# Cross-attention and a top-4 mixture of experts with a shared expert

A Trainium2 kernel in raw Bass, and a series of changes to it. Each change is traced through the code, then its result is given.

The kernel runs attention and routing over 16 blocks of 256 tokens, scatters the normalized rows into per-expert regions of `sent`, and then processes 136 tiles of 128 rows as 68 pairs. For each pair PE transposes the rows, multiplies by gate and up weights, transposes the activations into `act_banks[pair % 2]` and multiplies by down weights; ACT applies Silu, the DVE multiplies and copies banks out, and GpSimd scatters the results to `returned`. The shared expert works on eight groups of 512 tokens, `EARLY` of them ahead of the expert loop and the rest from `BEHIND` on after it. All eight PSUM banks are reused under several names, for example `b_s` as `gate_banks[1]` and as `act_banks[1]`. Every order between engines comes from explicit semaphore counts such as `act_et_psum`, `act_et_ready`, `down_ready` and `shared_added`.

## The inputs

The reference program's inputs, by name, type and shape:

~~~text
x: float32 [64, 64, 256]
ctx_2048: float32 [64, 64, 256]
mask_BxSx4224_bf0: bool [64, 64, 528]
L0_xattn_wq: float32 [256, 256]
L0_xattn_wk: float32 [256, 256]
L0_xattn_wv: float32 [256, 256]
L0_xattn_wo: float32 [256, 256]
L0_ffn_router_weight: float32 [32, 256]
L0_ffn_w_gate: float32 [32, 256, 96]
L0_ffn_w_up: float32 [32, 256, 96]
L0_ffn_w_down: float32 [32, 96, 256]
L0_ffn_sw_gate: float32 [256, 512]
L0_ffn_sw_up: float32 [256, 512]
L0_ffn_sw_down: float32 [512, 256]
L0_ffn_sgate_w: float32 [256, 1]
~~~

## The kernel

This version passes the check below. Parts that the changes do not touch are left out, as marked.

~~~python
from contextlib import ExitStack
import numpy as np
import concourse.bass as bass
from concourse import mybir
ALU = mybir.AluOpType
ACT = mybir.ActivationFunctionType
AXIS = mybir.AxisListType
F32 = mybir.dt.float32
F32R = mybir.dt.float32r
BF16 = mybir.dt.bfloat16
F16 = mybir.dt.float16
I32 = mybir.dt.int32
U32 = mybir.dt.uint32
P = 128
D = 256
DC = D // P
SEQ = 64
EXPERTS = 32
TOP = 4
F = 96
FS = 512
QUARTER = 32
EPS = 1e-5
SCALE = 1.0 / 16.0
ROW = D + 2 * TOP
RING = 6
BLOCK_SCATTERS = 2 * TOP
def build_xattn_moe(nc, x, ctx, ctx_t, wq_t, wk_t, wv_t, wo_t, router_t, w_gate_up, w_down,
                    sw_gate_up, sw_down, sent, returned, out):
    tokens = x.shape[0]
    tiles = tokens // P
    blocks = tiles // 2
    slot_tiles = (tokens * TOP + QUARTER * EXPERTS) // P
    whole_tiles = (tokens * TOP - (P - QUARTER) * EXPERTS) // P
    mixed_tiles = slot_tiles - whole_tiles
    columns = whole_tiles + 4 * mixed_tiles
    pairs = slot_tiles // 2
    groups = tokens // 512
    GT = 4
    FB = FS // P
    EARLY = 4
    SENT_A_STEP = 7
    HEADS = 4
    DOWNS = 4
    YR = 4
    FIRST_MIXED = 3
    LEAD = 2 * FIRST_MIXED
    assert blocks >= RING and pairs % 4 == 0 and tokens * TOP == tiles * P * TOP
    assert whole_tiles == LEAD + 3 * mixed_tiles + 2 and EARLY * 512 >= 4 * 2 * DC * F
    x_v = x.rearrange("(t p) d -> p t d", p=P)
    ctx_v = ctx.rearrange("(q k) d -> k q d", k=SEQ)
    ctx_t_v = ctx_t.rearrange("(c p) t -> p c t", p=P)
    out_v = out.rearrange("(t p) d -> p t d", p=P)
    sent_head = sent[0:EXPERTS * tokens].rearrange("(e r) w -> r e w", r=tokens)[0:P]
    returned_v = returned[P * slot_tiles:P * slot_tiles + tokens * TOP].rearrange("(t p k) d -> p t k d", p=P, k=TOP)
    with ExitStack() as stack:
        def sb(name, shape, dt=F32):
            return stack.enter_context(nc.sbuf_tensor(name, shape, dt))
        def sem(name):
            return stack.enter_context(nc.semaphore(name))
        def under(*parts):
            with ExitStack() as passing:
                return [passing.enter_context(nc.sbuf_tensor(name, [P, words], dt))
                        for name, words, dt in parts]
        def by_chunk(which, n=0):
            return which[:, n * DC * D:(n + 1) * DC * D].rearrange("p (c e) -> p c e", c=DC)
        def by_tile(which, n=0):
            return which[:, n * 2 * D:(n + 1) * 2 * D].rearrange("p (j d) -> p j d", j=2)
        resid = sb("resid", [P, tiles, D])
        hnt = sb("hnt", [P, DC, tokens])
# ... lines 71 to 165 left out
        last_c = sb("last_c", [EXPERTS, 2])
        ends_c = sb("ends_c", [EXPERTS, 2])
        starts_c = sb("starts_c", [EXPERTS, 2])
        shift_c = sb("shift_c", [EXPERTS, 2])
        meant = sb("meant", [P, 4, TOP])
        meant_no = sb("meant_no", [P, 4, TOP])
        back_to = sb("back_to", [P, 4])
        back = sb("back", [P, slot_tiles], I32)
        psum = [stack.enter_context(nc.psum_tensor(f"bank{i}", [P, 512], F32)) for i in range(8)]
        b_t, b_q, b_k, b_v, b_s, b_p, b_o, b_y = psum
        scores = b_s[:, 0:256].rearrange("p (j s k) -> p j s k", j=2, s=2)
        logit_view = b_p[:, 256:256 + 2 * (EXPERTS + 1)].rearrange("p (j e) -> p j e", j=2)
        pos_bank = b_p[:, 324:324 + 2 * EXPERTS]
        pos_view = pos_bank.rearrange("p (j e) -> p j e", j=2)
        count_view = b_p[0:EXPERTS, 400:401]
        ends_view = b_p[0:EXPERTS, 404:406]
        total_view = b_p[0:EXPERTS, 408:409]
        from_view, new_view = b_p[:, 0:columns], b_p[:, columns:2 * columns]
        gt_banks = (b_t, b_p)
        gu_views = [bank[:, 0:4 * F].rearrange("p (s f) -> p s f", s=2) for bank in (b_q, b_o)]
        down_banks = (b_k, b_y)
        act_banks = (b_v, b_s)
        gate_banks, up_banks, sum_banks = (b_q, b_s), (b_v, b_k), (b_y, b_o)
        S = {n: sem(n) for n in (
            "consts", "dve_consts", "no_rows", "shared_w", "expert_w", "down_w",
            "x_stats", "x_moments", "x_var", "rstd_ready", "xn_ready", "xnt_psum", "xnt_ready", "xnt_lo_ready",
            "w_hi_ready", "w_lo_ready",
            "q_psum", "qt_ready", "k_psum", "kt_ready", "v_psum", "v_ready",
            "scores_psum", "negmax_ready", "probs_ready", "probst_psum", "probst_ready",
            "o_psum", "o_ready", "ot_psum", "ot_ready", "ot_lo_ready", "y_psum", "rinv_ready", "attended",
            "h_stats_s", "h_moments_s", "h_var_s", "hn_ready", "hnt_psum", "hnt_ready",
            "logits_psum", "logits_ready", "numbered", "named_ready", "breath", "top_val_ready", "top_idx_ready",
            "onehot_ready", "chosen_ready", "taken_ready", "pos_psum", "pos_read", "slot_ready",
            "count_psum", "ends_psum", "table_psum", "route_dve", "route_act", "tables_ready",
            "gt_psum", "gt_ready", "gu_psum", "gate_e_ready", "act_e_ready",
            "act_et_psum", "act_et_ready", "down_psum", "down_ready",
            "gu_copied", "rounded", "dn_copied_act", "dn_copied_dve",
            "meant_ready", "meant_no_ready", "back_to_ready", "back_ready",
            "sg_psum", "su_psum", "silu_ready", "shared_act", "shared_psum", "unit_psum", "shared_added",
            "pick_step", "out_done")}
        w_in = [sem(f"{w}_in") for w in ("wq", "wk", "wv", "wo", "router")]
        x_in = [sem(f"x_in{u}") for u in range(2)]
        ctx_in = [sem(f"ctx_in{u}") for u in range(2)]
        ctxt_in = [sem(f"ctxt_in{u}") for u in range(2)]
        rows_sent = [sem(f"rows_sent{u}") for u in range(RING)]
        tile_in = [sem(f"tile_in{u}") for u in range(RING)]
        down_sent = [sem(f"down_sent{u}") for u in range(DOWNS)]
        picked_in = [sem(f"picked_in{u}") for u in range(YR)]
        AMID, BEHIND = groups, EARLY
        POOL_CONSTS = 17
        IDENT_MADE = 5
        WARMING = 24
        WARMING_ON = 3
        DVE_CONSTS = 2
        MARK = {"diffs": 1, "padded": 8, "from": 31, "gate_den": 35}
        def wait(eng, name, count):
            if count > 0:
                eng.wait_ge(S[name], count)
        def there(b):
            return 0 <= b < blocks
        def tile_of(t):
            return resid[:, t, :]
        def unit_after(pair):
            return None
        def mixed(pair):
            return (pair - FIRST_MIXED) % 2 == 0 and 0 <= (pair - FIRST_MIXED) // 2 < mixed_tiles
        def mixed_until(pair):
            return min(max((pair - FIRST_MIXED) // 2 + 1, 0), mixed_tiles)
        def column_of(pair):
            return 2 * pair + 3 * mixed_until(pair - 1)
        def tile_loads(pair):
            return sum(5 if mixed(p) else 2 for p in range(pair % RING, pair + 1, RING))
        def quarter(q):
            return slice(QUARTER * q, QUARTER * q + QUARTER)
        def sums_until(g):
            return g - (1 if g > AMID else 0)
        TURNS = ((0, 0, 1, 2), (1, 1, 1, 2), (1, 1, 1, 1), (1, 1, 1, 1))
        assert len(TURNS) == groups - BEHIND and sum(map(sum, TURNS)) == tiles // 2
        def weighed_by(g, f):
            done = sum(map(sum, TURNS[:max(g - BEHIND, 0)]))
            return done + (sum(TURNS[g - BEHIND][:f + 1]) if g >= BEHIND else 0)
        block = stack.enter_context(nc.Block())
        @block.sync
        def _(sp):
            def load_x(b):
                u, n = b % 2, b // 2
                if n > 0:
                    sp.wait_ge(x_in[u], 16 * n)
                sp.dma_start(resid[:, 2 * b:2 * b + 2, :], x_v[:, 2 * b:2 * b + 2, :]) \
                    .then_inc(x_in[u], 16)
            def load_ctx_t(b):
                wait(sp, "scores_psum", b - 1)
                sp.dma_start(ctxt_sb[b % 2], ctx_t_v[:, :, 256 * b:256 * b + 256]) \
                    .then_inc(ctxt_in[b % 2], 16)
            def load_ctx(b):
                wait(sp, "o_psum", b - 1)
                sp.dma_start(values[b % 2][0:SEQ, :, :], ctx_v[:, 4 * b:4 * b + 4, :]).then_inc(ctx_in[b % 2], 16)
            def load_experts(n):
                e = EXPERTS // blocks
                sp.dma_start(w_gu[:, :, e * n:e * n + e, :], w_gate_up[:, :, e * n:e * n + e, :]) \
                    .then_inc(S["expert_w"], 16)
# ... lines 267 to 292 left out
            for u in range(RING):
                sp.wait_ge(rows_sent[u], 16 * BLOCK_SCATTERS * len(range(u, blocks, RING)))
            for pair in range(pairs):
                u = pair % RING
                first, size = column_of(pair), QUARTER if mixed(pair) else P
                _, at = nc.values_load_multi_w_load_instructions(
                    tile_row[0:1, first:first + (5 if mixed(pair) else 2)], engines=[mybir.EngineType.SP],
                    min_val=0, max_val=EXPERTS * tokens - size,
                    skip_runtime_bounds_check_because="a tile's first row is a row of an expert's "
# ... lines 302 to 307 left out
                sp.dma_start(loaded[:, u, 1, :].bitcast(F32), sent[bass.ds(at[P // size], P), :]).then_inc(tile_in[u], 16)
            sp.wait_ge(S["down_psum"], pairs)
            for u in range(DOWNS):
                sp.wait_ge(down_sent[u], 32 * (pairs // DOWNS))
            for i in range(tiles // 2):
                wait(sp, "pick_step", 2 * TOP * (i - YR + 1))
                sp.dma_start(picked[i % YR], returned_v[:, 2 * i:2 * i + 2, :, :]) \
                    .then_inc(picked_in[i % YR], 16)
            sp.wait_ge(S["pick_step"], TOP * tiles)
            for t in range(tiles - GT, tiles):
                sp.wait_ge(S["shared_added"], t + 1)
                sp.dma_start(out_v[:, t, :], tile_of(t)).then_inc(S["out_done"], 16)
            sp.wait_ge(S["out_done"], 16 * (groups - 1 + GT))
        @block.gpsimd
        def _(pool):
# ... lines 323 to 353 left out
            def inverse_roots(n):
                first, last = (0 if there(n + 2) else 2), (4 if there(n - 3) else 2)
                if first < last:
                    wait(pool, "x_var", min(n + 3, blocks))
                    wait(pool, "h_var_s", n - 2)
                    wait(pool, "xn_ready", min(n + 2, blocks))
                    wait(pool, "hn_ready", n - 3)
                    pool.tensor_tensor(rstd[:, first:last], var_eps[:, first:last], neg_half[:, first:last],
                                       ALU.pow).then_inc(S["rstd_ready"], 1)
                    roots_made[0] += 1
# ... lines 364 to 366 left out
            def send():
# ... lines 368 to 375 left out
                pool.indirect_dma_start(
                    out=sent,
                    out_offset=bass.IndirectOffsetOnAxis(ap=slot[:, 2 * b + j, k:k + 1], axis=0),
                    in_=rows[:, u, j, :], in_offset=None).then_inc(rows_sent[u], 16)
            def breathe(times):
                for _ in range(times):
                    wait(pool, "breath", breaths[0] - len(pause) + 1)
                    pool.memset(pause[breaths[0] % len(pause)][:, :], 0.0).then_inc(S["breath"], 1)
                    breaths[0] += 1
            def may_send(n):
                return sent_now[0] < len(sends) and sends[sent_now[0]][0] <= n
# ... lines 387 to 398 left out
            for pair in range(pairs):
# ... lines 400 to 402 left out
                for s in range(2):
                    t = 2 * pair + s
                    if s == 1:
                        wait(pool, "act_e_ready", min(pair + 6, pairs))
                    pool.indirect_dma_start(
                        out=returned,
                        out_offset=bass.IndirectOffsetOnAxis(ap=back[:, t:t + 1], axis=0),
                        in_=down_e[u][:, s, :], in_offset=None).then_inc(down_sent[u], 16)
        @block.scalar
        def _(act):
# ... lines 413 to 422 left out
            def weight_hi(n):
                act.wait_ge(w_in[n], 16)
                act.copy(w_hi[n], w_att[n]).then_inc(S["w_hi_ready"], 1)
            def shared_silu(g, f):
                wait(act, "shared_psum", sums_until(g))
                wait(act, "sg_psum", FB * g + f + 1)
                act.activation(act_t[:, f, :], gate_banks[f % 2][:, :], ACT.Silu) \
                    .then_inc(S["silu_ready"], 1)
            def drain_silu(f):
                wait(act, "sg_psum", f + 1)
                act.activation(act_t[:, f, :], b_k[:, :], ACT.Silu).then_inc(S["silu_ready"], 1)
            weight_hi(0)
            weight_hi(1)
            def number(b):
                wait(act, "hn_ready", b + 1)
                act.copy(rows[:, b % RING, :, D + TOP:ROW], place_no[:, 2 * b:2 * b + 2, :]) \
                    .then_inc(S["numbered"], 1)
            def name(b):
                wait(act, "top_idx_ready", b + 1)
                act.activation(rows[:, b % RING, :, D:D + TOP], top_idx[b % 2][:, :, 0:TOP].bitcast(I32),
                               ACT.Identity, bias=one[:, :]).then_inc(S["named_ready"], 1)
# ... lines 444 to 506 left out
            def expert_gt(pair):
                wait(act, "gu_psum", pair - 1)
                wait(act, "gt_psum", pair + 1)
                act.copy(gt[pair % 2].rearrange("p s c q -> p (s c q)"), gt_banks[pair % 2][:, :]) \
                    .then_inc(S["gt_ready"], 1)
            def expert_silu(pair):
                wait(act, "act_et_psum", pair - 1)
                wait(act, "gu_psum", pair + 1)
                act.activation(act_e[pair % 2], gu_views[pair % 2][:, :, 0:F], ACT.Silu) \
                    .then_inc(S["gate_e_ready"], 1)
            copied_e = {}
            def experts_to_copy(pair):
                first = column_of(pair)
                more = 7 if mixed(pair + 2) else 0
                _, values = nc.values_load_multi_w_load_instructions(
                    tile_expert[0:1, first:first + 4 + more], engines=[mybir.EngineType.Activation],
                    min_val=0, max_val=EXPERTS - 1,
                    skip_runtime_bounds_check_because="a tile's first row over the rows of a region "
                                                      "is the number of an expert")
                copied_e[pair], copied_e[pair + 2] = values[0:4], values[7:11]
            def copy_gate_up(pair):
                if pair == FIRST_MIXED:
                    act.wait_ge(S["su_psum"], FB * EARLY)
                    act.wait_ge(S["expert_w"], 16 * blocks)
                wait(act, "gu_psum", pair - 1 if pair > FIRST_MIXED else 0)
                for q in range(4):
                    last = act.copy(gu_copy[:, q, :, :],
                                    w_gu[:, :, bass.ds(copied_e[pair][q], 1), :]
                                    .rearrange("p c e f -> p c (e f)"))
                last.then_inc(S["gu_copied"], 1)
            def copy_down(pair):
                if pair == FIRST_MIXED:
                    act.wait_ge(S["down_w"], 16)
                wait(act, "down_psum", pair - 1 if pair > FIRST_MIXED else 0)
                for q in (2, 3):
                    last = act.copy(dn_copy[:, q, :], w_dn[:, bass.ds(copied_e[pair][q], 1), :]
                                    .rearrange("f e d -> f (e d)"))
                last.then_inc(S["dn_copied_act"], 1)
# ... lines 545 to 547 left out
            for pair in range(pairs):
# ... lines 549 to 558 left out
                if k is not None and k < 2 * FB and k % 2 == 0:
                    wait(act, "sg_psum", FB * AMID + k // 2 + 1)
                    act.activation(act_t[:, k // 2, :], b_s[:, :], ACT.Silu).then_inc(S["silu_ready"], 1)
            def store(g):
                act.wait_ge(S["pick_step"], TOP * GT * (g + 1))
                act.wait_ge(S["shared_added"], GT * (g + 1))
                act.dma_start(out_v[:, GT * g:GT * (g + 1), :], resid[:, GT * g:GT * (g + 1), :]) \
                    .then_inc(S["out_done"], 16)
# ... lines 567 to 578 left out
        def _(pe):
            pe.wait_ge(S["consts"], IDENT_MADE)
            def warm(times):
                for n in range(times):
                    pe.transpose(b_y[:, P * (n % 4):P * (n % 4) + P], ident[:, :], ident[:, :])
            warm(WARMING)
            pe.wait_ge(S["consts"], POOL_CONSTS)
            pe.wait_ge(S["dve_consts"], DVE_CONSTS)
            def three_products(out_view, column, stationary, moving, late_sem=None, count=0):
                terms = [(0, 0), (0, 1), (1, 0)] if column else [(0, 0), (1, 0), (0, 1)]
                for n, (s_part, m_part) in enumerate(terms):
                    if n == 2 and late_sem is not None:
                        wait(pe, late_sem, count)
                    for c in range(DC):
                        last = pe.matmul(out_view, stationary(s_part, c), moving(m_part, c),
                                         start=(n == 0 and c == 0), stop=(n == 2 and c == DC - 1))
                return last
            def shared_products(g, f, bank, first_column, done):
                at = first_column + P * f
                for c in range(DC):
                    last = pe.matmul(bank[:, :], ws_gu[:, c, at:at + P],
                                     hnt[:, c, 512 * g:512 * g + 512],
                                     start=(c == 0), stop=(c == DC - 1))
                last.then_inc(S[done], 1)
            def shared_gate(g, f):
                wait(pe, "silu_ready", FB * g + f - 1)
                shared_products(g, f, gate_banks[f % 2], 0, "sg_psum")
            def shared_up(g, f):
                wait(pe, "shared_act", FB * g + f - 1)
                shared_products(g, f, up_banks[f % 2], FS, "su_psum")
            def shared_gate_up(g, f):
                shared_gate(g, f)
                shared_up(g, f)
            def last_down(g):
                wait(pe, "shared_added", GT * g)
                for f in range(FB):
                    wait(pe, "shared_act", FB * g + f + 1)
                    for t in range(GT):
                        last = pe.matmul(sum_banks[t // 2][:, 256 * (t % 2):256 * (t % 2) + 256],
                                         act_t[:, f, P * t:P * t + P], ws_d[:, f, :],
                                         start=(f == 0 and t % 2 == 0),
                                         stop=(f == FB - 1 and t % 2 == 1))
                        if f == FB - 1 and t % 2 == 1:
                            last.then_inc(S["shared_psum"], 1)
            def shared_down(g):
                wait(pe, "shared_added", GT * g)
                for f in range(FB):
                    wait(pe, "shared_act", FB * g + f + 1)
                    for t in range(GT):
                        last = pe.matmul(sum_banks[t // 2][:, 256 * (t % 2):256 * (t % 2) + 256],
                                         act_t[:, f, P * t:P * t + P], ws_d[:, f, :],
                                         start=(f == 0 and t % 2 == 0),
                                         stop=(f == FB - 1 and t % 2 == 1))
                last.then_inc(S["shared_psum"], 1)
            def projection(b, n, bank, name):
                w = (w_hi[n], w_lo[n])
                if b == 0:
                    pe.wait_ge(S["w_lo_ready"], n + 1)
                wait(pe, "xnt_ready", b + 1)
                for m in range(DC):
                    last = three_products(bank[:, 256 * m:256 * m + 256], False,
                                          lambda part, c: w[part][:, c, P * m:P * m + P],
                                          lambda part, c: (xnt_hi, xnt_lo)[part][:, c, :],
                                          "xnt_lo_ready", b + 1)
                last.then_inc(S[name], 1)
# ... lines 644 to 780 left out
            pe.matmul(count_view, taken[blocks % 2][:, 0, :], ones_h[:, 0:1], start=True, stop=True) \
                .then_inc(S["count_psum"], 1)
            for g in range(1, EARLY):
                for f in range(FB):
                    shared_gate_up(g, f)
                    if g == 1 and f == 0:
                        pe.wait_ge(S["route_dve"], MARK["padded"])
                        pe.matmul(ends_view, upto[:, :], padded_c[:, :], start=True, stop=True)
                        pe.matmul(total_view, ones_e[:, 0:EXPERTS], padded_c[:, 0:1],
                                  start=True, stop=True).then_inc(S["ends_psum"], 1)
                    if g == 1 and f == 1:
                        pe.wait_ge(S["route_dve"], MARK["from"])
                        pe.matmul(from_view, ones_e[:, :], tile_from, start=True, stop=True)
# ... lines 794 to 810 left out
            def experts_of(pair):
                first = column_of(pair) + (4 if mixed(pair) else 0)
                _, values = nc.values_load_multi_w_load_instructions(
                    tile_expert[0:1, first:first + (1 if mixed(pair) else 2)], engines=[mybir.EngineType.PE],
                    min_val=0, max_val=EXPERTS - 1,
                    skip_runtime_bounds_check_because="a tile's first row over the rows of a region "
                                                      "is the number of an expert")
                return values
            def expert_up(pair, e):
                wait(pe, "gt_ready", pair + 1)
                wait(pe, "act_e_ready", pair - 1)
                view, rows_t = gu_views[pair % 2], gt[pair % 2]
                for s in (1, 0):
                    if s == 0 and mixed(pair):
                        wait(pe, "gu_copied", mixed_until(pair))
                    for c in range(DC):
                        if s == 0 and mixed(pair):
                            for q in range(4):
                                last = pe.matmul(view[quarter(q), 0, :], rows_t[:, 0, c, quarter(q)],
                                                 gu_copy[:, q, c, :], start=(c == 0), stop=(c == DC - 1),
                                                 tile_position=(0, QUARTER * q))
                        else:
                            last = pe.matmul(view[:, s, :], rows_t[:, s, c, :],
                                             w_gu[:, c, bass.ds(e[s - 2 + len(e)], 1), :]
                                             .rearrange("p e f -> p (e f)"),
                                             start=(c == 0), stop=(c == DC - 1))
                last.then_inc(S["gu_psum"], 1)
            def expert_act_transpose(pair):
                wait(pe, "act_e_ready", pair + 1)
                wait(pe, "act_et_ready", pair - 1)
                for s in range(2):
                    last = pe.transpose(act_banks[pair % 2][0:F, P * s:P * s + P].bitcast(F32R),
                                        act_e_r[pair % 2][:, s, :], ident_r[:, :])
                last.then_inc(S["act_et_psum"], 1)
            def expert_down(pair, e):
                wait(pe, "down_ready", pair - 1)
                wait(pe, "act_et_ready", pair + 1)
                bank, act = down_banks[pair % 2], act_et[pair % 3]
                if mixed(pair):
                    wait(pe, "dn_copied_act", mixed_until(pair))
                    wait(pe, "dn_copied_dve", mixed_until(pair))
                for s in range(2):
                    if s == 0 and mixed(pair):
                        for q in range(4):
                            pe.matmul(bank[quarter(q), 0:D], act[:, 0, quarter(q)], dn_copy[:, q, :],
                                      start=True, stop=True, tile_position=(0, QUARTER * q))
                    else:
                        last = pe.matmul(bank[:, D * s:D * s + D], act[:, s, :],
                                         w_dn[:, bass.ds(e[s - 2 + len(e)], 1), :].rearrange("p e d -> p (e d)"),
                                         start=True, stop=True)
                last.then_inc(S["down_psum"], 1)
            def shared_unit(k):
                g, f, t = AMID, k // 2, k - 2 * FB
                if t >= 0:
                    wait(pe, "shared_act", FB * g + FB)
                    wait(pe, "shared_added", GT * g + t)
                    for f in range(FB):
                        last = pe.matmul(b_s[:, 0:256], act_t[:, f, P * t:P * t + P], ws_d[:, f, :],
                                         start=(f == 0), stop=(f == FB - 1))
                    last.then_inc(S["unit_psum"], 1)
                elif k % 2 == 0:
                    wait(pe, "shared_psum", g)
                    wait(pe, "silu_ready", FB * g + f)
                    wait(pe, "shared_act", FB * g + f)
                    shared_products(g, f, b_s, 0, "sg_psum")
                else:
                    wait(pe, "silu_ready", FB * g + f + 1)
                    shared_products(g, f, b_s, FS, "su_psum")
            expert_transpose(0)
            expert_transpose(1)
            e = [experts_of(0), experts_of(1)]
            expert_up(0, e[0])
            pe.wait_ge(S["shared_added"], GT * EARLY)
            for pair in range(pairs):
                ahead = pair + 2 < pairs
                if ahead:
                    e.append(experts_of(pair + 2))
                    expert_transpose(pair + 2)
                if pair > 0:
                    expert_act_transpose(pair - 1)
                if pair + 1 < pairs:
                    expert_up(pair + 1, e[pair + 1])
                if pair > 2:
                    expert_down(pair - 3, e[pair - 3])
                if unit_after(pair) is not None:
                    shared_unit(unit_after(pair))
            expert_act_transpose(pairs - 1)
            expert_down(pairs - 3, e[pairs - 3])
            pe.wait_ge(S["shared_added"], GT * BEHIND)
            shared_gate(BEHIND, 0)
            expert_down(pairs - 2, e[pairs - 2])
            wait(pe, "act_et_ready", pairs)
            shared_gate(BEHIND, 1)
            expert_down(pairs - 1, e[pairs - 1])
            shared_up(BEHIND, 0)
            pe.wait_ge(S["down_ready"], pairs - 1)
            shared_up(BEHIND, 1)
            pe.wait_ge(S["down_ready"], pairs)
            for g in range(BEHIND, groups):
                for f in range(2 if g == BEHIND else 0, FB):
                    shared_gate_up(g, f)
                if g < groups - 1:
                    shared_down(g)
                else:
                    last_down(g)
        @block.vector
        def _(dve):
            dve.memset(first_exp[:, :], 0.0).then_inc(S["dve_consts"], 1)
            dve.memset(one[:, :], 1.0).then_inc(S["dve_consts"], 1)
            def row_stats(b, st, st_sem):
                for j in range(2):
                    last = dve.bn_stats(st[:, j, :], tile_of(2 * b + j))
                last.then_inc(S[st_sem], 1)
            def row_moments(b, st, st_sem, mo, mo_sem):
                wait(dve, st_sem, b + 1)
                for j in range(2):
                    last = dve.bn_aggr(mo[:, j, :], st[:, j, :])
                last.then_inc(S[mo_sem], 1)
            def roots_until(n):
                return n + 3
            def add_eps(b, mo, mo_sem, first, var_sem):
                wait(dve, mo_sem, b + 1)
                dve.tensor_scalar(var_eps[:, first:first + 2], mo[:, :, 1], EPS, None, ALU.add) \
                    .then_inc(S[var_sem], 1)
            def weight_lo(n):
                dve.wait_ge(S["w_hi_ready"], n + 1)
                dve.tensor_tensor(w_lo[n], w_att[n], w_hi[n].bitcast(F32), ALU.subtract) \
                    .then_inc(S["w_lo_ready"], 1)
            def normalize(b, mo, first, dst, done):
                for j in range(2):
                    last = dve.tensor_scalar(dst[:, j, 0:D], tile_of(2 * b + j), mo[:, j, 0:1],
                                             rstd[:, first + j:first + j + 1], ALU.subtract, ALU.mult)
                last.then_inc(S[done], 1)
            def shared_mul(g, f):
                wait(dve, "silu_ready", FB * g + f + 1)
                wait(dve, "su_psum", FB * g + f + 1)
                dve.tensor_tensor(act_t[:, f, :], up_banks[f % 2][:, :], act_t[:, f, :], ALU.mult) \
                    .then_inc(S["shared_act"], 1)
            def drain_mul(f):
                wait(dve, "silu_ready", f + 1)
                wait(dve, "su_psum", f + 1)
                dve.tensor_tensor(act_t[:, f, :], b_v[:, :], act_t[:, f, :], ALU.mult) \
                    .then_inc(S["shared_act"], 1)
            def shared_add(g):
                wait(dve, "shared_psum", sums_until(g) + 1)
                for t in range(GT):
                    if g == groups - 1 and t == 2:
                        dve.wait_ge(S["shared_psum"], sums_until(g) + 2)
                    tile = tile_of(GT * g + t)
                    dve.scalar_tensor_tensor(
                        tile, sum_banks[t // 2][:, 256 * (t % 2):256 * (t % 2) + 256],
                        shared_gate[:, GT * g + t:GT * g + t + 1], tile, ALU.mult, ALU.add) \
                        .then_inc(S["shared_added"], 1)
            for n in range(-2, blocks + 6):
# ... lines 965 to 1086 left out
            made = [0]
            def made_by(ins, mark=None):
                ins.then_inc(S["route_dve"], 1)
                made[0] += 1
                if mark is not None:
                    assert MARK[mark] == made[0], (mark, made[0])
                return made[0]
            def after(count):
                dve.wait_ge(S["route_dve"], count)
# ... lines 1096 to 1129 left out
            made_by(dve.tensor_scalar(tile_here, tile_no, starts_c[:, 0:1], None, ALU.is_ge))
            n = made_by(dve.tensor_scalar(mixed_here[:, narrow], tile_no[:, narrow], starts_c[:, 1:2], None,
                                          ALU.is_ge))
            after(n)
# ... lines 1134 to 1164 left out
            def in_place(table, lo, hi):
                return table[:, lo:hi].rearrange("p (g s) -> p g s", g=mixed_tiles)
            middle = slice(LEAD, LEAD + 3 * mixed_tiles)
            turns = in_place(tile_row, LEAD, columns - 2)
# ... lines 1169 to 1176 left out
            for q in range(4):
                last = dve.tensor_scalar(lanes_mixed[quarter(q), :], lanes_after[quarter(q), :],
                                         float(QUARTER * q - F), None, ALU.add)
            last.then_inc(S["tables_ready"], 1)
            dve.wait_ge(S["tables_ready"], 5)
            dve.tensor_scalar(expert_of, row_of, tokens.bit_length() - 1, None,
                              ALU.logical_shift_right).then_inc(S["tables_ready"], 1)
            dve.tensor_scalar(tile_expert, tile_row, tokens.bit_length() - 1, None,
                              ALU.logical_shift_right).then_inc(S["tables_ready"], 1)
            dve.wait_ge(S["tables_ready"], 7)
            dve.tensor_scalar(tile_named, expert_of, 1.0, None, ALU.add) \
                .then_inc(S["tables_ready"], 1)
            dve.wait_ge(S["tables_ready"], 9)
            def owned(place, news, lanes, names):
                return dve.scalar_tensor_tensor(place, news, lanes, names, ALU.is_gt, ALU.mult)
            places = in_place(tile_owner, LEAD, slot_tiles - 2)
            owned(tile_owner[:, 0:LEAD], new_view[:, 0:LEAD], lanes_after[:, :], tile_named[:, 0:LEAD])
# ... lines 1194 to 1204 left out
            made_by(dve.tensor_reduce(top_sum[:, :], combine[:, :, :], AXIS.X, ALU.add))
            n = made_by(dve.tensor_scalar(gate_den[:, :], gate_den[:, :], 1.0, None, ALU.add))
            after(n)
            n = made_by(dve.reciprocal(shared_gate[:, :], gate_den[:, :]))
            made_by(dve.reciprocal(top_sum[:, :], top_sum[:, :]), "gate_den")
            after(made[0])
            made_by(dve.tensor_tensor(combine[:, :, :], combine[:, :, :],
                                      top_sum[:, :].unsqueeze(2).broadcast_to([P, tiles, TOP]),
                                      ALU.mult))
            shared_add(0)
            for g in range(1, EARLY):
                for f in range(2 if g == 1 else 0, FB):
                    shared_mul(g, f)
                if g + 1 < EARLY:
                    shared_add(g)
            dve.wait_ge(S["tables_ready"], 10)
            shared_add(EARLY - 1)
            def expert_act(pair):
                wait(dve, "gate_e_ready", pair + 1)
                dve.tensor_tensor(act_e[pair % 2], gu_views[pair % 2][:, :, F:2 * F], act_e[pair % 2],
                                  ALU.mult).then_inc(S["act_e_ready"], 1)
            def expert_act_copy(pair):
                wait(dve, "down_psum", pair - 2)
                wait(dve, "act_et_psum", pair + 1)
                dve.tensor_copy(act_et[pair % 3].rearrange("p s q -> p (s q)"),
                                act_banks[pair % 2][0:F, 0:2 * P]) \
                    .then_inc(S["act_et_ready"], 1)
            def expert_down_copy(pair):
                u = pair % DOWNS
                if pair >= DOWNS:
                    dve.wait_ge(down_sent[u], 32 * (pair // DOWNS))
                wait(dve, "down_psum", pair + 1)
                dve.tensor_copy(down_e[u].rearrange("p s d -> p (s d)"), down_banks[pair % 2][:, :]) \
                    .then_inc(S["down_ready"], 1)
            def back_of(half, step):
                u = 2 * half % RING
                first = 4 * half
                meta = loaded[:, u:u + 2, :, D:ROW].bitcast(F32).rearrange("p u s w -> p (u s) w")
                if step == 0:
                    for v in range(2):
                        dve.wait_ge(tile_in[u + v], 16 * tile_loads(2 * half + v))
                    wait(dve, "meant_no_ready", half)
                    dve.tensor_tensor(meant[:, :, :], meta[:, :, 0:TOP],
                                      tile_owner[:, first:first + 4].unsqueeze(2)
                                      .broadcast_to([P, 4, TOP]), ALU.is_equal) \
                        .then_inc(S["meant_ready"], 1)
                if step == 1:
# ... lines 1252 to 1264 left out
            def unit_add(t):
                wait(dve, "unit_psum", t + 1)
                tile = tile_of(GT * AMID + t)
                dve.scalar_tensor_tensor(tile, b_s[:, 0:256], shared_gate[:, GT * AMID + t:GT * AMID + t + 1],
                                         tile, ALU.mult, ALU.add).then_inc(S["shared_added"], 1)
            copied_e = {}
            def experts_to_copy(pair):
                first = column_of(pair)
                more = 7 if mixed(pair + 2) else 0
                _, values = nc.values_load_multi_w_load_instructions(
                    tile_expert[0:1, first:first + 2 + more], engines=[mybir.EngineType.DVE],
                    min_val=0, max_val=EXPERTS - 1,
                    skip_runtime_bounds_check_because="a tile's first row over the rows of a region "
                                                      "is the number of an expert")
                copied_e[pair], copied_e[pair + 2] = values[0:2], values[7:9]
            def copy_down(pair):
                if pair == FIRST_MIXED:
                    dve.wait_ge(S["down_w"], 16)
                wait(dve, "down_psum", pair - 1 if pair > FIRST_MIXED else 0)
                for q in (0, 1):
                    last = dve.tensor_copy(dn_copy[:, q, :], w_dn[:, bass.ds(copied_e[pair][q], 1), :]
                                           .rearrange("f e d -> f (e d)"))
                last.then_inc(S["dn_copied_dve"], 1)
            for pair in range(pairs):
                expert_act(pair)
                if pair % 2 == 0:
# ... lines 1291 to 1304 left out
                k = unit_after(pair - 1)
                if k is not None and k < 2 * FB and k % 2 == 1:
                    f = k // 2
                    wait(dve, "silu_ready", FB * AMID + f + 1)
                    wait(dve, "su_psum", FB * AMID + f + 1)
                    dve.tensor_tensor(act_t[:, f, :], b_s[:, :], act_t[:, f, :], ALU.mult) \
                        .then_inc(S["shared_act"], 1)
                if k is not None and k >= 2 * FB:
                    unit_add(k - 2 * FB)
            expert_down_copy(pairs - 4)
            expert_act_copy(pairs - 1)
            expert_down_copy(pairs - 3)
            expert_down_copy(pairs - 2)
            expert_down_copy(pairs - 1)
            def weigh(i, g):
                wait(dve, "shared_added", GT * g)
                dve.wait_ge(picked_in[i % YR], 16 * (i // YR + 1))
                for k in range(TOP):
# ... lines 1323 to 1339 left out
_OUT = ((64, 64, 256), "float32")
def kernel(x, ctx_2048, mask_BxSx4224_bf0, L0_xattn_wq, L0_xattn_wk, L0_xattn_wv, L0_xattn_wo,
# ... lines 1342 to 1345 left out
    def laid(a):
        return np.ascontiguousarray(a)
# ... lines 1348 to 1369 left out
    args = {name: nc.dram_tensor(name, a.shape, mybir.dt.from_np(a.dtype), kind="ExternalInput").ap()
            for name, a in arrays.items()}
    tokens = xs.shape[0]
    sent = nc.dram_tensor("sent", (EXPERTS * tokens + P, ROW), F32, kind="Internal").ap()
    returned = nc.dram_tensor("returned", (2 * tokens * TOP + EXPERTS * P, width), F32, kind="Internal").ap()
    out = nc.dram_tensor("out", (tokens, width), F32, kind="ExternalOutput").ap()
# ... lines 1376 to 1379 left out
~~~

## The check

Each version is built for the chip and then run in the instruction-level simulator with its race detector on. The run must end, and the outputs must be finite and agree with the reference within bounds. A version can fail by a data race (a PSUM bank conflict among them), a semaphore race, a deadlock, NaN or inf, wrong values, a read of memory that it has not written, or a refusal by the build. The simulator fills memory that was never written with NaN and refuses most reads of bytes that still belong to an earlier tile.

## Change 1, to the kernel above

~~~diff
--- before.py
+++ after.py
@@ -899,7 +899,6 @@
             pe.wait_ge(S["shared_added"], GT * BEHIND)
             shared_gate(BEHIND, 0)
             expert_down(pairs - 2, e[pairs - 2])
-            wait(pe, "act_et_ready", pairs)
             shared_gate(BEHIND, 1)
             expert_down(pairs - 1, e[pairs - 1])
             shared_up(BEHIND, 0)
~~~

The change removes PE's wait for `act_et_ready` to reach `pairs`, which stood just before `shared_gate(BEHIND, 1)`. Two things are to be checked: whether `expert_down(pairs - 1)` still reads `act_et` only after `expert_act_copy(pairs - 1)` has written it, and whether the DVE's last read of `b_s` as an entry of `act_banks` is complete before `shared_gate(BEHIND, 1)` writes that bank.

`expert_act_copy(pairs - 1)` writes `act_et[67 % 3]` on the DVE and raises `act_et_ready` from 67 to 68. `expert_down(pairs - 1)` has its own `wait(pe, "act_et_ready", pair + 1)`, which is 68, ahead of the matmuls that read this slot. The first place holds.

Pair 67 is odd, so its transposes lie in `act_banks[1]`, which is `b_s`, and the copy reads `b_s` on partitions 0 to 95. `shared_gate(BEHIND, 1)` writes `gate_banks[1]`, the same bank, on all 128 partitions. Before that write PE has passed `shared_added` at 16, raised by `shared_add` calls that precede the expert loop, `silu_ready` at 16, raised by ACT, and in `expert_down(pairs - 2)` `down_ready` at 65 and `act_et_ready` at 67.

The 65th `down_ready` comes from `expert_down_copy(pairs - 4)`, the DVE call directly before `expert_act_copy(pairs - 1)`. These counts stop one instruction short of the copy, and 68 is awaited only in the call after the gate products. PE's write and the DVE's read of `b_s` are unordered: a data race.

Verdict: it fails with a data race.

Result: the version failed with a data race.

~~~text
PsumBankConflict: PSUM bank conflict (core 0): PE WRITE(bank4) and the earlier DVE READ(bank4) both use PSUM bank 4, partitions 0-31, and nothing orders them: the earlier instruction is DVE instruction #974 and engine PE is only synchronized with DVE instructions through #973. Two engines may not access one 2048-byte PSUM bank within the same 32-partition quadrant at the same time, reads included and whether or not their bytes overlap (here partitions 0-95 on DVE and 0-127 on PE): the bank is one single-ported RAM per partition and the hardware does not arbitrate. On trn2 the NEFF runs to completion and NRT reports TRAINIUM_NC_ERROR_TYPE_PSUM_COLLISION (NRT_EXEC_COMPLETED_WITH_ERR, code 1004), a colliding read can return corrupted data and a colliding Activation or DVE write is mostly dropped; measured for every pairing of a PE write, an Activation read or write and a DVE read or write in one block, clean across quadrants and across banks. Order the two with a semaphore wait, or put them on different banks. (neuron-cc's scheduler fences such pairs, in a pass concourse does not run; Tile serializes the accesses to each PSUM bank.)
[cut]
~~~

## Change 2, to the kernel above

~~~diff
--- before.py
+++ after.py
@@ -38,7 +38,7 @@
     groups = tokens // 512
     GT = 4
     FB = FS // P
-    EARLY = 4
+    EARLY = 3
     SENT_A_STEP = 7
     HEADS = 4
     DOWNS = 4
@@ -184,7 +184,6 @@
         gt_banks = (b_t, b_p)
         gu_views = [bank[:, 0:4 * F].rearrange("p (s f) -> p s f", s=2) for bank in (b_q, b_o)]
         down_banks = (b_k, b_y)
-        act_banks = (b_v, b_s)
         gate_banks, up_banks, sum_banks = (b_q, b_s), (b_v, b_k), (b_y, b_o)
         S = {n: sem(n) for n in (
             "consts", "dve_consts", "no_rows", "shared_w", "expert_w", "down_w",
@@ -211,7 +210,7 @@
         tile_in = [sem(f"tile_in{u}") for u in range(RING)]
         down_sent = [sem(f"down_sent{u}") for u in range(DOWNS)]
         picked_in = [sem(f"picked_in{u}") for u in range(YR)]
-        AMID, BEHIND = groups, EARLY
+        AMID, BEHIND = EARLY, EARLY + 1
         POOL_CONSTS = 17
         IDENT_MADE = 5
         WARMING = 24
@@ -226,7 +225,8 @@
         def tile_of(t):
             return resid[:, t, :]
         def unit_after(pair):
-            return None
+            k = (pair - 4) // 5
+            return k if (pair - 4) % 5 == 0 and 0 <= k < 2 * FB + GT else None
         def mixed(pair):
             return (pair - FIRST_MIXED) % 2 == 0 and 0 <= (pair - FIRST_MIXED) // 2 < mixed_tiles
         def mixed_until(pair):
@@ -239,7 +239,7 @@
             return slice(QUARTER * q, QUARTER * q + QUARTER)
         def sums_until(g):
             return g - (1 if g > AMID else 0)
-        TURNS = ((0, 0, 1, 2), (1, 1, 1, 2), (1, 1, 1, 1), (1, 1, 1, 1))
+        TURNS = ((0, 1, 0, 3), (1, 1, 0, 3), (1, 1, 0, 2), (1, 1, 1, 0))
         assert len(TURNS) == groups - BEHIND and sum(map(sum, TURNS)) == tiles // 2
         def weighed_by(g, f):
             done = sum(map(sum, TURNS[:max(g - BEHIND, 0)]))
@@ -837,9 +837,9 @@
                 last.then_inc(S["gu_psum"], 1)
             def expert_act_transpose(pair):
                 wait(pe, "act_e_ready", pair + 1)
-                wait(pe, "act_et_ready", pair - 1)
+                wait(pe, "act_et_ready", pair)
                 for s in range(2):
-                    last = pe.transpose(act_banks[pair % 2][0:F, P * s:P * s + P].bitcast(F32R),
+                    last = pe.transpose(b_v[0:F, P * s:P * s + P].bitcast(F32R),
                                         act_e_r[pair % 2][:, s, :], ident_r[:, :])
                 last.then_inc(S["act_et_psum"], 1)
             def expert_down(pair, e):
@@ -1227,7 +1227,7 @@
                 wait(dve, "down_psum", pair - 2)
                 wait(dve, "act_et_psum", pair + 1)
                 dve.tensor_copy(act_et[pair % 3].rearrange("p s q -> p (s q)"),
-                                act_banks[pair % 2][0:F, 0:2 * P]) \
+                                b_v[0:F, 0:2 * P]) \
                     .then_inc(S["act_et_ready"], 1)
             def expert_down_copy(pair):
                 u = pair % DOWNS
~~~

The change lowers `EARLY` to 3, runs group `AMID` as units in `b_s` between expert pairs, and puts every activation transpose in `b_v`. Two things are to be checked: whether each `expert_act_transpose` write of `b_v` follows the previous `expert_act_copy` read without a circular wait, and whether `shared_unit` writes `b_s` only after its Silu, multiply and `unit_add` readers finish.

`expert_act_transpose(pair)` waits for `act_et_ready` at `pair`, the count that `expert_act_copy(pair - 1)` raises on finishing its read of `b_v`. That copy needs `act_et_psum` at `pair`, from the transposes in PE iteration `pair`, and `down_psum` at `pair - 3`, from `expert_down(pair - 4)` in iteration `pair - 1`. The waiting transposes stand in iteration `pair + 1`, behind both, so each write follows the read and no circle closes between them.

No activation transpose uses `b_s` now. Units k = 0 to 11 follow pairs 4, 9, ... 59. Gate unit f waits for `silu_ready` and `shared_act` at 12 + f, so the bank's last reader, the Silu of `shared_gate(2, 3)` for f = 0 and the previous unit's multiply after that, is done. The up unit waits for `silu_ready` at 13 + f, raised by the Silu of the gate sums. Sum unit t waits for `shared_act` at 16 and `shared_added` at 12 + t, that is, from t = 1 on, for `unit_add(t - 1)`.

Groups 0 to 2 give `shared_added` 12 and the four `unit_add` calls bring 16, which meets PE's wait for `GT * BEHIND`. Only then does `shared_gate` reuse `b_s`.

Verdict: it passes the check.

Result: the version passed the check.

## Change 3, on top of change 2

~~~diff
--- before.py
+++ after.py
@@ -899,7 +899,6 @@
             pe.wait_ge(S["shared_added"], GT * BEHIND)
             shared_gate(BEHIND, 0)
             expert_down(pairs - 2, e[pairs - 2])
-            wait(pe, "act_et_ready", pairs)
             shared_gate(BEHIND, 1)
             expert_down(pairs - 1, e[pairs - 1])
             shared_up(BEHIND, 0)
~~~

The change removes PE's wait for `act_et_ready` to reach `pairs`, which stood just before `shared_gate(BEHIND, 1)`. Two things are to be checked: whether every earlier reader of `b_s`, `unit_add` included, has finished before `shared_gate(BEHIND, 1)` writes it, and whether `expert_act_copy(pairs - 1)` has finished reading `b_v` before `shared_up(BEHIND, 0)` writes it.

In the expert loop `b_s` is read by the unit Silus, the unit multiplies and `unit_add`; activation transposes and copies use `b_v`. Each multiply waits for its Silu, and PE's sum units wait for `shared_act` at 16, the fourth multiply of group 3. The four `unit_add` calls raise `shared_added` from 12 to 16, and `pe.wait_ge(S["shared_added"], GT * BEHIND)` stands ahead of `shared_gate(BEHIND, 0)`, hence ahead of `shared_gate(BEHIND, 1)` too. All those reads are complete when `b_s` is written.

`expert_act_copy(67)` reads `b_v` and then raises `act_et_ready` to 68. `shared_up(BEHIND, 0)` writes `up_banks[0]`, which is `b_v`, and on PE it stands behind `expert_down(pairs - 1)`. That call executes `wait(pe, "act_et_ready", pair + 1)`, again 68, so PE cannot reach the up products until the copy is done.

The count does arrive: the copy needs `act_et_psum` at 68, from `expert_act_transpose(pairs - 1)`, and `down_psum` at 65, from `expert_down(64)` in iteration 67. Both stand earlier on PE.

Verdict: it passes the check.

Result: the version passed the check.

## Change 4, to the kernel above

~~~diff
--- before.py
+++ after.py
@@ -1227,7 +1227,7 @@
                 wait(dve, "down_psum", pair - 2)
                 wait(dve, "act_et_psum", pair + 1)
                 dve.tensor_copy(act_et[pair % 3].rearrange("p s q -> p (s q)"),
-                                act_banks[pair % 2][0:F, 0:2 * P]) \
+                                b_v[0:F, 0:2 * P]) \
                     .then_inc(S["act_et_ready"], 1)
             def expert_down_copy(pair):
                 u = pair % DOWNS
~~~

The change makes `expert_act_copy` read `b_v` for every pair, where it read `act_banks[pair % 2]`, and leaves `expert_act_transpose` as it is. Two things are to be checked: whether `b_v` holds the transposes of the pair being copied, for odd and even pairs alike, and whether the wait on `act_et_ready` for `pair - 1` keeps PE from writing `b_v` during that read.

`expert_act_transpose(pair)` writes `act_banks[pair % 2]`: `b_v` for even pairs, `b_s` for odd ones. An even pair's copy, behind `act_et_psum` at `pair + 1`, finds its own transposes in `b_v`. Pair 1's transposes lie in `b_s`, while its copy reads `b_v`, where only even pairs are written. Every odd pair therefore takes another pair's activations, a fault in values.

Pair 1's copy waits for `act_et_psum` at 2, which says nothing of pair 2. Pair 2's transposes write `b_v` after `act_e_ready` at 3 and `wait(pe, "act_et_ready", pair - 1)` at 1, raised by pair 0's copy. The count 3 comes from `expert_act(2)`, and the copies trail `expert_act`: `expert_act_copy(pairs - 1)` stands after the loop. Neither side waits for the other.

Both touch bank `b_v` on partitions 0 to 95, and the Trainium skill's page "PSUM — Partial Sum Buffer" states that such accesses by two engines collide without arbitration. The race detector meets this at the first odd pair; the wrong values would appear only when outputs are compared.

Verdict: it fails with a data race.

Result: the version failed with a data race.

~~~text
PsumBankConflict: PSUM bank conflict (core 0): DVE READ(bank3) and the earlier PE WRITE(bank3) both use PSUM bank 3, partitions 0-31, and nothing orders them: the earlier instruction is PE instruction #1492 and engine DVE is only synchronized with PE instructions through #1476. Two engines may not access one 2048-byte PSUM bank within the same 32-partition quadrant at the same time, reads included and whether or not their bytes overlap (here partitions 0-95 on PE and 0-95 on DVE): the bank is one single-ported RAM per partition and the hardware does not arbitrate. On trn2 the NEFF runs to completion and NRT reports TRAINIUM_NC_ERROR_TYPE_PSUM_COLLISION (NRT_EXEC_COMPLETED_WITH_ERR, code 1004), a colliding read can return corrupted data and a colliding Activation or DVE write is mostly dropped; measured for every pairing of a PE write, an Activation read or write and a DVE read or write in one block, clean across quadrants and across banks. Order the two with a semaphore wait, or put them on different banks. (neuron-cc's scheduler fences such pairs, in a pass concourse does not run; Tile serializes the accesses to each PSUM bank.)
[cut]
~~~
